# A change to a kernel

A Trainium2 kernel in raw Bass. Each change is traced through the code before it is run; then its result is given, and at the end why.

## The inputs

From the reference program:

~~~python
kernel_name = 'mk_lm_tower_d1_tok_ids1024_r4_0fcf2e'
~~~

The reference program's inputs, by name, type and shape:

~~~text
x: int32 [8, 512]
L0_tok_emb: float32 [8000, 256]
L0_attn_Wk: float32 [256, 1024]
L0_attn_Wv: float32 [256, 1024]
L0_attn_Wo: float32 [1024, 256]
L0_attn_gate: float32 [16, 2]
L0_attn_freqs: float32 [16, 64]
L0_ffn_w1: float32 [1024, 256]
L0_ffn_conv_w: float32 [1024, 1, 3]
L0_ffn_conv_b: float32 [1024]
L0_ffn_w2: float32 [256, 1024]
~~~

## The kernel

This version passes the check below. Parts that the changes do not touch are left out, as marked.

~~~python
from contextlib import ExitStack
import numpy as np
import concourse.bass as bass
from concourse import mybir
F32 = mybir.dt.float32
F16 = mybir.dt.float16
I32 = mybir.dt.int32
U32 = mybir.dt.uint32
ALU = mybir.AluOpType
ACT = mybir.ActivationFunctionType
AX = mybir.AxisListType
P = 128
SEQS, T, D, C = 8, 512, 256, 1024
VOCAB = 8000
TT = T // P
CT = C // P
DT = D // P
ROWS = SEQS * TT
GROUPS = 4
GC = CT // GROUPS
ROUND = 1.5 * 2.0**23
UNIT = 64.0
ROUND_UNIT = ROUND * UNIT
TURN = 2.0 * np.pi
PHASE = 10.0
KEY_SCALE = float(np.float32(PHASE * UNIT / TURN))
SIN_SCALE = float(np.nextafter(np.float32(TURN / UNIT), np.float32(0)))
TURN_HI = np.floor(TURN * 2**12) / 2**12
TURN_LO = float(np.float32(TURN - TURN_HI))
INV_TURN = float(np.float32(1 / TURN))
PI_DOWN = float(np.nextafter(np.float32(np.pi), np.float32(0)))
HALF_PI = float(np.float32(np.pi / 2))
Q16 = 1536.0
LN_EPS = 1e-5
QUANT_EPS = 1e-5
UP = {3: (0, 1, 2), 4: (3, 4, 5), 5: (6, 7, None)}
def up_tiles(j, ffn):
    return UP.get(j, (None,) * 3) if ffn else (None,) * 3
def upto(b, j, per=CT):
    return b * per + (j + 1)
def wait_for(eng, sem, count):
    if isinstance(count, int) and count <= 0:
        return
    eng.wait_ge(sem, count)
def build(nc, tokens, emb, w_key, w_value, w_out, small, w_up, w_down, shape_consts, out):
    with ExitStack() as ctx:
        def sb(name, shape, dt=F32):
            return ctx.enter_context(nc.sbuf_tensor(name, shape, dt))
        def ps(name, shape, dt=F32):
            return ctx.enter_context(nc.psum_tensor(name, shape, dt))
        def sem(name):
            return ctx.enter_context(nc.semaphore(name))
        idx = sb("idx", [P, ROWS], I32)
        h = sb("h", [P, ROWS * D])
        inv_sqrt = sb("inv_sqrt", [P, TT])
        smalls = sb("smalls", [P, CT * 7])
        freq = smalls[:, 0:CT]
        gate = smalls[:, CT:3 * CT].rearrange("p (c g) -> p c g", g=2)
        taps_in = smalls[:, 3 * CT:6 * CT]
        bias = smalls[:, 6 * CT:7 * CT]
        taps = sb("taps", [P, CT * 3])
        key_w = sb("key_w", [P, 2, DT, C], F16)
        value_w = sb("value_w", [P, 2, DT, C], F16)
        out_w = sb("out_w", [P, CT, D])
        up_w = sb("up_w", [P, DT, C], F16)
        down_w = sb("down_w", [P, CT, D], F16)
        ident = sb("ident", [P, P])
        ident16 = sb("ident16", [P, P], F16)
        minus_ident = sb("minus_ident", [P, P])
        minus_ident16 = sb("minus_ident16", [P, P], F16)
        ones = sb("ones", [P, P])
        ones16 = sb("ones16", [P, 1], F16)
        minus_q16 = sb("minus_q16", [1, P], F16)
        down_colsum = sb("down_colsum", [1, D], F16)
        half_pi = sb("half_pi", [P, 1])
        c_eps = sb("c_eps", [P, TT])
        c_minus_half = sb("c_minus_half", [P, TT])
        c_minus_one = sb("c_minus_one", [P, TT])
        rotor = sb("rotor", [P, CT, 2, T])
        stats1 = sb("stats1", [P, TT, 6])
        norm1 = sb("norm1", [P, TT, 2])
        rstd1 = sb("rstd1", [P, 2, TT])
        offset1 = sb("offset1", [P, 2, TT])
        stats2 = sb("stats2", [P, TT, 6])
        norm2 = sb("norm2", [P, TT, 2])
        rstd2 = sb("rstd2", [P, 2, TT])
        offset2 = sb("offset2", [P, 2, TT])
        aggregate_go = sb("aggregate_go", [P, 1])
        h2 = sb("h2", [P, TT, D])
        x_norm = sb("x_norm", [P, TT, D])
        x_parts = sb("x_parts", [P, 2, DT, T], F16)
        xq_parts = sb("xq_parts", [P, 2, DT, T], F16)
        rounded = sb("rounded", [P, T])
        whole = sb("whole", [P, T])
        key = [sb(f"key{i}", [P, 2, T + 1]) for i in range(4)]
        prod = [sb(f"prod{i}", [P, 4, T]) for i in range(2)]
        mem = [sb(f"mem{i}", [P, 4, T + 2]) for i in range(2)]
        rot = sb("rot", [P, 4, T])
        att = [sb(f"att{i}", [P, T]) for i in range(2)]
        hid = sb("hid", [P, CT, T])
        hid_q = [sb(f"hid_q{i}", [P, C], F16) for i in range(2)]
        hid_qt = [sb(f"hid_qt{i}", [P, CT, P], F16) for i in range(2)]
        amax = sb("amax", [P, TT])
        x_unscale = sb("x_unscale", [P, TT])
        x_scale = sb("x_scale", [P, TT])
        hmax = sb("hmax", [P, TT])
        h_unscale = sb("h_unscale", [P, TT])
        h_scale = sb("h_scale", [P, TT])
        out_scale = sb("out_scale", [P, TT])
        abs_sum = sb("abs_sum", [P, 2])
        w_mean = sb("w_mean", [P, 2])
        w_scale = sb("w_scale", [P, 2])
        key_stage = prod[0][:, :, :].rearrange("p a t -> p (a t)")
        value_stage = prod[1][:, :, :].rearrange("p a t -> p (a t)")
        mem_flat = [m[:, :, :].rearrange("p a t -> p (a t)") for m in mem]
        up_stage = mem_flat[0][:, 0:DT * C]
        down_stage = mem_flat[1][:, 0:CT * D]
        pos_row = h2[:, 0:2, :].rearrange("p a d -> p (a d)")
        angles = [rotor[:, g * GC:(g + 1) * GC, 0, :] for g in range(GROUPS)]
        turns = [hid[:, g * GC:(g + 1) * GC, :] for g in range(GROUPS)]
        uv_ps = ps("uv_ps", [P, 2 * T])
        u_ps, v_ps = uv_ps[:, 0:T], uv_ps[:, T:2 * T]
        o_ps = ps("o_ps", [P, TT, D])
        turn_ps = ps("turn_ps", [P, 2 * T])
        hp = [ps(f"hp{i}", [P, T]) for i in range(2)]
        turned_hid = [turn_ps[:, :], uv_ps[:, :]]
        qt_ps = [hp[0][:, :].bitcast(F16), o_ps[:, 0:2, :].rearrange("p a d -> p (a d)").bitcast(F16)]
        down_ps = [hp[1][:, 0:D], o_ps[:, 2, :]]
        def buffer(p, i, buffers):
            return buffers[i % 2 if isinstance(p, int) and p == SEQS - 1 else 0]
        idx_in, key_in, value_in, out_w_in = sem("idx_in"), sem("key_in"), sem("value_in"), sem("out_w_in")
        up_in, down_in, small_in = sem("up_in"), sem("down_in"), sem("small_in")
        encoded = [sem("encoded_first"), sem("encoded_second"), sem("encoded_others")]
        gathered = [sem("gathered_first"), sem("gathered_second"), sem("gathered_others")]
# ... lines 135 to 143 left out
        x_ready, xt_ready, x_hi, x_rest, x_lo = (
            sem("x_ready"), sem("xt_ready"), sem("x_hi"), sem("x_rest"), sem("x_lo"))
        u_ready, v_ready, round_ready, frac_ready = sem("u_ready"), sem("v_ready"), sem("round_ready"), sem("frac_ready")
        whole_ready = sem("whole_ready")
        abs_ready, trig_ready, prod_ready = sem("abs_ready"), sem("trig_ready"), sem("prod_ready")
        scanned, filled, post_ready, pair_ready, att_ready, out_done = (
            sem("scanned"), sem("filled"), sem("post_ready"), sem("pair_ready"), sem("att_ready"), sem("out_done"))
        h2_ready, stats2_ready, norm2_ready, rstd2_step = (
            sem("h2_ready"), sem("stats2_ready"), sem("norm2_ready"), sem("rstd2_step"))
# ... lines 153 to 157 left out
        ht_ready, hscale_step, outscale_ready, hq_ready, qt_ready, qt_copied, down_ready, y_ready = (
            sem("ht_ready"), sem("hscale_step"), sem("outscale_ready"), sem("hq_ready"), sem("qt_ready"),
            sem("qt_copied"), sem("down_ready"), sem("y_ready"))
        out_bank, last_pair, last_turned = sem("out_bank"), sem("last_pair"), sem("last_turned")
        stored = sem("stored")
        def h_tile(b, i, n=1):
            return h[:, bass.ds((b * TT + i) * D, n * D)]
        block = ctx.enter_context(nc.Block())
        @block.sync
# ... lines 167 to 182 left out
            def store(b):
                wait_for(sp, y_ready, upto(b, TT - 1, TT))
                sp.dma_start(out[:, bass.ds(b * TT * D, TT * D)], h_tile(b, 0, TT)).then_inc(stored, 16)
# ... lines 186 to 189 left out
        def _(pool):
            pool.memset(ident[:, :], 0.0).then_inc(idents_cleared, 1)
            pool.memset(ident16[:, :], 0.0).then_inc(idents_cleared, 1)
            pool.memset(minus_ident[:, :], 0.0).then_inc(idents_cleared, 1)
            pool.memset(minus_ident16[:, :], 0.0).then_inc(idents_cleared, 1)
            pool.iota(hid[:, CT - 1, :].bitcast(I32), pattern=[[1, T]], base=0, channel_multiplier=0).then_inc(pos_set, 1)
            def gather(b):
                part = min(b, 2)
                if b <= 2:
                    pool.wait_ge(encoded[part], 16)
                for i in range(b * TT, (b + 1) * TT):
                    pool.indirect_dma_start(
                        out=h[:, i * D:(i + 1) * D], out_offset=None, in_=emb,
                        in_offset=bass.IndirectOffsetOnAxis(ap=idx[:, i:i + 1].bitcast(U32), axis=0),
                        bounds_check=VOCAB - 1, oob_is_err=True, compute_op=ALU.add).then_inc(gathered[part], 16)
            def rsqrt(norm, rstd, step, base):
                shifted, result = rstd[:, 0, :], rstd[:, 1, :]
                pool.tensor_tensor(shifted, norm[:, :, 1], c_eps[:, :], ALU.add).then_inc(step, 1)
                wait_for(pool, step, base + 1)
                pool.tensor_tensor(result, shifted, c_minus_half[:, :], ALU.pow).then_inc(step, 1)
            def scales(norm, rstd, offset, step, base):
                rsqrt(norm, rstd, step, base)
                minus_mean, result = offset[:, 0, :], offset[:, 1, :]
                pool.tensor_tensor(minus_mean, norm[:, :, 0], c_minus_one[:, :], ALU.mult).then_inc(step, 1)
                wait_for(pool, step, base + 3)
                pool.tensor_tensor(result, minus_mean, rstd[:, 1, :], ALU.mult).then_inc(step, 1)
            def norm1_scales(b):
                wait_for(pool, norm1_ready, b + 1)
                wait_for(pool, x_ready, b)
                scales(norm1, rstd1, offset1, rstd1_step, b * 4)
            def norm2_scales(p):
                wait_for(pool, norm2_ready, p + 1)
                scales(norm2, rstd2, offset2, rstd2_step, p * 4)
            pool.wait_ge(idx_in, 16)
            gather(0)
            pool.wait_ge(idents_cleared, 4)
            for m, diagonal in ((ident, 1.0), (ident16, 1.0), (minus_ident, -1.0), (minus_ident16, -1.0)):
                pool.affine_select(out=m[:, :], in_=m[:, :], compare_op=ALU.not_equal, fill=diagonal, base=0,
                                   pattern=[[-1, P]], channel_multiplier=1).then_inc(idents_set, 1)
            pool.wait_ge(consts_set, 1)
            norm1_scales(0)
            for b in range(1, SEQS):
                gather(b)
            def fill(b, j):
                wait_for(pool, scanned, upto(b, j))
                m, q = mem[j % 2], prod[j % 2]
                pool.tensor_tensor(m[:, :, 1:T + 1:2], m[:, :, 0:T:2], q[:, :, 0:T:2], ALU.add).then_inc(filled, 1)
            def add_parts(b, j):
                wait_for(pool, post_ready, upto(b, j))
                pool.tensor_tensor(rot[:, 0:2, :], rot[:, 0:2, :], rot[:, 2:4, :], ALU.add).then_inc(pair_ready, 1)
                wait_for(pool, pair_ready, upto(b, j))
                wait_for(pool, out_done, upto(b, j - 2))
                pool.tensor_tensor(att[j % 2][:, :], rot[:, 0, :], rot[:, 1, :], ALU.add).then_inc(att_ready, 1)
            def sequence(b, ffn, more):
                for j in range(CT):
                    if ffn and j == 0:
                        add_parts(b - 1, CT - 1)
                    fill(b, j)
                    if ffn and j == 1:
                        norm2_scales(b - 1)
                    if more and j == 1:
                        norm1_scales(b + 1)
                    if j > 0:
                        add_parts(b, j - 1)
            sequence(0, False, True)
            with pool.Fori(1, SEQS - 1) as b:
                sequence(b, True, True)
            sequence(SEQS - 1, True, False)
            norm2_scales(SEQS - 1)
        @block.scalar
        def _(act):
            act.preload_act_table_set("silu_and_others")
            act.wait_ge(pos_set, 1)
            act.activation(pos_row[:, :], hid[:, CT - 1, :].bitcast(I32), ACT.Copy).then_inc(pos_ready, 1)
            act.wait_ge(small_in, 16)
            act.wait_ge(pos_ready, 1)
            for g in range(GROUPS):
                for c in range(g * GC, (g + 1) * GC):
                    a = act.activation(rotor[:, c, 0, :], pos_row[:, :], ACT.Copy, scale=freq[:, c:c + 1])
                a.then_inc(angle_ready, 1)
                act.wait_ge(angle_ready, g + 1)
                act.activation(turns[g], angles[g], ACT.Copy, scale=INV_TURN, bias=ROUND).then_inc(turns_rounded, 1)
                act.wait_ge(turns_rounded, g + 1)
                act.activation(turns[g], turns[g], ACT.Copy, bias=-ROUND).then_inc(turns_ready, 1)
            act.wait_ge(key_in, 16)
            act.activation(key_w[:, 0, :, :].rearrange("p k c -> p (k c)"), key_stage, ACT.Copy,
                           scale=KEY_SCALE).then_inc(key_hi, 1)
            def turns_again(g):
                act.wait_ge(angle_step, 2 * (g + 1))
                act.activation(turns[g], angles[g], ACT.Copy, scale=INV_TURN, bias=ROUND).then_inc(turns_rounded, 1)
                act.wait_ge(turns_rounded, GROUPS + g + 1)
                act.activation(turns[g], turns[g], ACT.Copy, bias=-ROUND).then_inc(turns_ready, 1)
            act.wait_ge(zeros_set, 1)
            def rotor_trig(g):
                act.wait_ge(angle_step, 2 * GROUPS + 2 * (g + 1))
                act.activation(turns[g], angles[g], ACT.Abs).then_inc(rotor_abs, 1)
                act.activation(rotor[:, g * GC:(g + 1) * GC, 1, :], angles[g], ACT.Sin).then_inc(rotor_abs, 1)
                act.wait_ge(rotor_abs, 2 * g + 2)
                act.activation(angles[g], turns[g], ACT.Sin, bias=half_pi[:, :], scale=-1.0).then_inc(rotor_ready, 1)
            def normalise(b):
                for i in range(TT):
                    x = act.activation(x_norm[:, i, :], h_tile(b, i), ACT.Identity, scale=rstd1[:, 1, i:i + 1],
                                       bias=offset1[:, 1, i:i + 1])
                x.then_inc(x_ready, 1)
            def split_high(b, k):
                wait_for(act, xt_ready, upto(b, k, DT))
                if k == 0:
                    wait_for(act, v_ready, upto(b, -1))
                act.activation(x_parts[:, 0, k, :], uv_ps[:, k * T:(k + 1) * T], ACT.Copy).then_inc(x_hi, 1)
            def split_low(b, k):
                wait_for(act, x_rest, upto(b, k, DT))
                act.activation(x_parts[:, 1, k, :], uv_ps[:, k * T:(k + 1) * T], ACT.Copy).then_inc(x_lo, 1)
            def normalise2(p):
                wait_for(act, rstd2_step, (p + 1) * 4)
                for i in range(TT):
                    x = act.activation(x_norm[:, i, :], h2[:, i, :], ACT.Identity, scale=rstd2[:, 1, i:i + 1],
                                       bias=offset2[:, 1, i:i + 1])
                x.then_inc(x2_ready, 1)
            def round_x(p):
                wait_for(act, quant_step, p * 4 + 3)
                for i in range(TT):
                    x = act.activation(x_norm[:, i, :], x_norm[:, i, :], ACT.Copy, scale=x_scale[:, i:i + 1], bias=ROUND)
                x.then_inc(quant_step, 1)
            def split_xq_high(p):
                wait_for(act, xqt_ready, p + 1)
                act.activation(xq_parts[:, 0, :, :].rearrange("p k t -> p (k t)"), turn_ps[:, :], ACT.Copy).then_inc(xq_hi, 1)
            def split_xq_low(p):
                wait_for(act, xq_rest, p + 1)
                act.activation(xq_parts[:, 1, :, :].rearrange("p k t -> p (k t)"), turn_ps[:, :], ACT.Copy).then_inc(xq_lo, 1)
            def round_phase(b, j):
                wait_for(act, u_ready, upto(b, j))
                wait_for(act, whole_ready, upto(b, j - 1))
                act.activation(rounded[:, :], u_ps[:, :], ACT.Copy, bias=ROUND_UNIT).then_inc(round_ready, 1)
                wait_for(act, round_ready, upto(b, j))
                wait_for(act, frac_ready, upto(b, j - 1))
                act.activation(whole[:, :], rounded[:, :], ACT.Copy, bias=-ROUND_UNIT).then_inc(whole_ready, 1)
            def trig(b, j):
                k = key[j % 4]
                wait_for(act, post_ready, upto(b, j - 4))
                wait_for(act, frac_ready, upto(b, j))
                act.activation(k[:, 0, 1:T + 1], u_ps[:, :], ACT.Abs).then_inc(abs_ready, 1)
                act.activation(k[:, 1, 1:T + 1], u_ps[:, :], ACT.Sin, scale=SIN_SCALE)
                wait_for(act, abs_ready, upto(b, j))
                act.activation(k[:, 0, 1:T + 1], k[:, 0, 1:T + 1], ACT.Sin, bias=half_pi[:, :],
                               scale=-SIN_SCALE).then_inc(trig_ready, 1)
            def conv_mid(p, i):
                wait_for(act, up_ready, upto(p, i))
                act.activation(hid[:, i, :], hp[i % 2][:, :], ACT.Copy, scale=taps[:, 3 * i + 1:3 * i + 2]).then_inc(mid_ready, 1)
            def silu(p, i):
                wait_for(act, conv_ready, upto(p, i))
                act.activation(hid[:, i, :], hid[:, i, :], ACT.Silu, bias=bias[:, i:i + 1]).then_inc(hid_ready, 1)
            def quantise(p, i):
                wait_for(act, hscale_step, upto(p, i, TT) * 3)
                if i >= 2:
                    wait_for(act, qt_ready, upto(p, i - 2, TT))
                act.activation(hid_q[i % 2][:, :], buffer(p, i, turned_hid), ACT.Copy, bias=Q16,
                               scale=h_scale[:, i:i + 1]).then_inc(hq_ready, 1)
            def copy_qt(p, i):
                wait_for(act, qt_ready, upto(p, i, TT))
                if i >= 2:
                    wait_for(act, down_ready, upto(p, i - 2, TT))
                act.activation(hid_qt[i % 2][:, :, :].rearrange("p c t -> p (c t)"), buffer(p, i, qt_ps),
                               ACT.Copy).then_inc(qt_copied, 1)
            def sequence(b, ffn, more):
                p = b - 1
                for j in range(CT):
                    first, second, third = up_tiles(j, ffn)
                    before_third = up_tiles(j - 1, ffn)[2]
                    next_first = up_tiles(j + 1, ffn)[0]
                    if ffn and j == 6:
                        copy_qt(p, 0)
                        quantise(p, 1)
                    if more and j == 3:
                        wait_for(act, rstd1_step, (b + 2) * 4)
                    if j < CT - 1:
                        round_phase(b, j + 1)
                        if ffn and j == 2:
                            round_x(p)
                        if before_third is not None:
                            silu(p, before_third)
                        if second is not None:
                            conv_mid(p, second)
                        if first is not None:
                            silu(p, first)
                        trig(b, j + 1)
                        if ffn and j == 2:
                            split_xq_high(p)
                            split_xq_low(p)
                    elif more:
                        split_high(b + 1, 0)
                        if ffn:
                            copy_qt(p, 2)
                        split_low(b + 1, 0)
                        split_high(b + 1, 1)
                        split_low(b + 1, 1)
                        if ffn:
                            quantise(p, 3)
                        round_phase(b + 1, 0)
                        if ffn:
                            copy_qt(p, 3)
                        trig(b + 1, 0)
                    else:
                        copy_qt(p, 2)
                        quantise(p, 3)
                        copy_qt(p, 3)
                    if third is not None:
                        conv_mid(p, third)
                    if second is not None:
                        silu(p, second)
                    if not ffn and j in (0, 2, 4):
                        rotor_trig(j // 2 + 1)
                    if more and j == 3:
                        normalise(b + 1)
                    if ffn and j == 1:
                        normalise2(p)
                    if next_first is not None:
                        conv_mid(p, next_first)
                    if ffn and j == 5:
                        quantise(p, 0)
                    if ffn and j == 6:
                        copy_qt(p, 1)
                        quantise(p, 2)
# ... lines 412 to 419 left out
            act.wait_ge(value_in, 16)
            act.activation(value_w[:, 0, :, :].rearrange("p k c -> p (k c)"), value_stage, ACT.Copy,
                           scale=UNIT).then_inc(value_hi, 1)
            turns_again(2)
# ... lines 424 to 427 left out
            act.wait_ge(colsum_ready, 1)
            act.activation(down_colsum[:, :], hp[1][0:1, 0:D], ACT.Copy).then_inc(colsum_set, 1)
            sequence(0, False, True)
            with act.Fori(1, SEQS - 1) as b:
# ... lines 432 to 436 left out
            for k in range(DT):
                act.wait_ge(last_turned, k + 1)
                act.activation(xq_parts[:, 0, k, :], turn_ps[:, k * T:(k + 1) * T], ACT.Copy).then_inc(xq_hi, 1)
            for i in range(CT):
                conv_mid(last, i)
# ... lines 442 to 450 left out
        def _(pe):
# ... lines 452 to 455 left out
            def turn_half(dest, k):
                for i in range(TT):
                    tr = pe.matmul(dest[:, k * T + i * P:k * T + (i + 1) * P], x_norm[:, i, k * P:(k + 1) * P],
                                   ident[:, :], is_transpose=True, start=i == 0, stop=False, skip_group_check=True)
                return tr
            def take_off(dest, parts, k):
                return pe.matmul(dest[:, k * T:(k + 1) * T], minus_ident16[:, :], parts[:, 0, k, :], start=False,
                                 stop=True, skip_group_check=True)
            def turn_tokens(b, k):
                if k == 0:
                    wait_for(pe, x_ready, b + 1)
                    wait_for(pe, trig_ready, upto(b, -1))
                else:
                    wait_for(pe, prod_ready, upto(b, -1))
                turn_half(uv_ps, k).then_inc(xt_ready, 1)
            def take_off_high(b, k):
                wait_for(pe, x_hi, upto(b, k, DT))
                take_off(uv_ps, x_parts, k).then_inc(x_rest, 1)
            def project(ps_tile, weights, j, signal, more=False):
                n = 0
                for w, x in ((0, 0), (1, 0), (0, 1)):
                    for k in range(DT):
                        mm = pe.matmul(ps_tile[:, :], weights[:, w, k, j * P:(j + 1) * P], x_parts[:, x, k, :],
                                       start=n == 0, stop=n == 3 * DT - 1 and not more,
                                       skip_group_check=more)
                        n += 1
                mm.then_inc(signal, 1)
            def project_key(b, j):
                if j == 0:
                    wait_for(pe, x_lo, upto(b, -1, DT) + DT)
                wait_for(pe, trig_ready, upto(b, j - 1))
                project(u_ps, key_w, j, u_ready, more=True)
            def project_value(b, j):
                wait_for(pe, prod_ready, upto(b, j - 1))
                project(v_ps, value_w, j, v_ready)
            def drop_turns(b, j):
                wait_for(pe, whole_ready, upto(b, j))
                pe.matmul(u_ps[:, :], minus_ident[:, :], whole[:, :], start=False, stop=True,
                          skip_group_check=True).then_inc(frac_ready, 1)
            def project_out(b, j):
                wait_for(pe, att_ready, upto(b, j))
                if j == 0:
                    wait_for(pe, h2_ready, b)
                for i in range(TT):
                    mm = pe.matmul(o_ps[:, i, :], att[j % 2][:, i * P:(i + 1) * P], out_w[:, j, :],
                                   start=j == 0 and i % 2 == 0, stop=j == CT - 1, skip_group_check=True)
                    if isinstance(b, int) and b == SEQS - 1 and j == CT - 1 and i % 2 == 1:
                        mm.then_inc(out_bank, 1)
                if not (isinstance(b, int) and b == SEQS - 1 and j == CT - 1):
                    mm.then_inc(out_done, 1)
            def turn_xq(p):
                wait_for(pe, xq_ready, p + 1)
                turn_half(turn_ps, 0)
                turn_half(turn_ps, 1).then_inc(xqt_ready, 1)
            def take_off_xq(p):
                wait_for(pe, xq_hi, p + 1)
                take_off(turn_ps, xq_parts, 0)
                take_off(turn_ps, xq_parts, 1).then_inc(xq_rest, 1)
            def up(p, i):
                if i == 0:
                    wait_for(pe, xq_lo, p + (DT if isinstance(p, int) and p == SEQS - 1 else 1))
                if i >= 2:
                    wait_for(pe, conv_ready, upto(p, i - 2))
                for x in range(2):
                    for k in range(DT):
                        mm = pe.matmul(hp[i % 2][:, :], up_w[:, k, i * P:(i + 1) * P], xq_parts[:, x, k, :],
                                       start=x == 0 and k == 0, stop=x == 1 and k == DT - 1)
                mm.then_inc(up_ready, 1)
            def turn_hid(p, i):
                two = isinstance(p, int) and p == SEQS - 1
                if i == 0:
                    wait_for(pe, hid_ready, upto(p, CT - 1))
                elif not two:
                    wait_for(pe, hq_ready, upto(p, i - 1, TT))
                elif i >= 2:
                    wait_for(pe, hq_ready, upto(p, i - 2, TT))
                for c in range(CT):
                    tr = pe.transpose(buffer(p, i, turned_hid)[:, c * P:(c + 1) * P], hid[:, c, i * P:(i + 1) * P],
                                      ident[:, :])
                tr.then_inc(ht_ready, 1)
            def turn_q(p, i):
                two = isinstance(p, int) and p == SEQS - 1
                wait_for(pe, hq_ready, upto(p, i, TT))
                if i >= (2 if two else 1):
                    wait_for(pe, qt_copied, upto(p, i - (2 if two else 1), TT))
                for c in range(CT):
                    tr = pe.transpose(buffer(p, i, qt_ps)[:, c * P:(c + 1) * P], hid_q[i % 2][:, c * P:(c + 1) * P],
                                      ident16[:, :])
                tr.then_inc(qt_ready, 1)
            def down(p, i):
                two = isinstance(p, int) and p == SEQS - 1
                wait_for(pe, qt_copied, upto(p, i, TT))
                if i == 0:
                    wait_for(pe, conv_ready, upto(p, CT - 1))
                elif not two or i >= 2:
                    wait_for(pe, y_ready, upto(p, i - (2 if two else 1), TT))
                for c in range(CT):
                    pe.matmul(buffer(p, i, down_ps), hid_qt[i % 2][:, c, :], down_w[:, c, :], start=c == 0, stop=False)
                pe.matmul(buffer(p, i, down_ps), minus_q16[:, :], down_colsum[:, :], start=False,
                          stop=True).then_inc(down_ready, 1)
            def sequence(b, ffn, more):
                p = b - 1
                for j in range(CT):
                    _, second, third = up_tiles(j, ffn)
                    next_first = up_tiles(j + 1, ffn)[0]
                    if ffn and j == 6:
                        turn_hid(p, 1)
                        turn_q(p, 0)
                    if j < CT - 1:
                        project_key(b, j + 1)
                        if second is not None:
                            up(p, second)
                        if ffn and j == 1:
                            project_out(p, CT - 1)
                        project_value(b, j + 1)
                        if ffn and j == 6:
                            down(p, 0)
                        drop_turns(b, j + 1)
                        if ffn and j == 2:
                            turn_xq(p)
                            take_off_xq(p)
                    else:
                        if ffn:
                            turn_hid(p, 3)
                        if more:
                            turn_tokens(b + 1, 0)
                        if ffn:
                            turn_q(p, 2)
                        if more:
                            take_off_high(b + 1, 0)
                            turn_tokens(b + 1, 1)
                            take_off_high(b + 1, 1)
                        if ffn:
                            down(p, 2)
                        if more:
                            project_key(b + 1, 0)
                        if ffn:
                            turn_q(p, 3)
                        if more:
                            project_value(b + 1, 0)
                            drop_turns(b + 1, 0)
                        if ffn:
                            down(p, 3)
                    if third is not None:
                        up(p, third)
                    if ffn and j == 6:
                        turn_hid(p, 2)
                        turn_q(p, 1)
                    if ffn and j == 5:
                        turn_hid(p, 0)
                    if j >= 2:
                        project_out(b, j - 2)
                    elif ffn and j == 0:
                        project_out(p, CT - 2)
                    if next_first is not None:
                        up(p, next_first)
                    if ffn and j == 6:
                        down(p, 1)
# ... lines 614 to 647 left out
        def _(dve):
# ... lines 649 to 653 left out
            dve.memset(minus_q16[:, :], -Q16)
            for k in key:
                dve.memset(k[:, :, 0:1], 0.0)
            dve.memset(half_pi[:, :], HALF_PI).then_inc(zeros_set, 1)
# ... lines 658 to 670 left out
            def subtract_turns(g, n, parts):
                dve.wait_ge(turns_ready, n + 1)
                for k, part in enumerate(parts):
                    if k:
                        dve.wait_ge(angle_step, 2 * n + k)
                    dve.scalar_tensor_tensor(angles[g], turns[g], -part, angles[g], ALU.mult, ALU.add).then_inc(angle_step, 1)
            def subtract_again(g):
                subtract_turns(g, GROUPS + g, (TURN,))
                dve.wait_ge(angle_step, 2 * (GROUPS + g) + 1)
                dve.tensor_scalar(angles[g], angles[g], PI_DOWN, -PI_DOWN, ALU.min, ALU.max).then_inc(angle_step, 1)
            def split_weights(w, stage, scale, high):
                dve.wait_ge(high, 1)
                dve.scalar_tensor_tensor(w[:, 1, :, :].rearrange("p k c -> p (k c)"), stage, scale,
                                         w[:, 0, :, :].rearrange("p k c -> p (k c)"), ALU.mult,
                                         ALU.subtract).then_inc(weights_split, 1)
            subtract_turns(0, 0, (TURN_HI, TURN_LO))
            dve.wait_ge(up_in, 16)
            dve.tensor_reduce(abs_sum[:, 0:1], up_stage, AX.X, ALU.add, apply_absolute_value=True).then_inc(abs_summed, 1)
            subtract_turns(1, 1, (TURN_HI, TURN_LO))
            statistics(0)
            subtract_turns(2, 2, (TURN_HI, TURN_LO))
            subtract_turns(3, 3, (TURN_HI, TURN_LO))
            split_weights(key_w, key_stage, KEY_SCALE, key_hi)
            dve.wait_ge(down_in, 16)
            dve.tensor_reduce(abs_sum[:, 1:2], down_stage, AX.X, ALU.add, apply_absolute_value=True).then_inc(abs_summed, 1)
            subtract_again(0)
            dve.wait_ge(abs_total, 1)
            dve.tensor_scalar(w_mean[:, :], hp[0][:, 0:2], 1.0 / (C * D), QUANT_EPS, ALU.mult, ALU.max).then_inc(w_step, 1)
            dve.wait_ge(w_step, 1)
            dve.reciprocal(w_scale[:, :], w_mean[:, :]).then_inc(w_step, 1)
            dve.tensor_scalar(taps[:, :], taps_in, w_mean[:, 0:1], None, ALU.mult)
            dve.wait_ge(w_step, 2)
            for n, stage in enumerate((up_stage, down_stage)):
                dve.tensor_scalar(stage, stage, w_scale[:, n:n + 1], 1.0, ALU.mult, ALU.min).then_inc(w_step, 1)
            for n, stage in enumerate((up_stage, down_stage)):
                dve.wait_ge(w_step, 3 + n)
                dve.tensor_scalar(stage, stage, -1.0, ROUND, ALU.max, ALU.add).then_inc(w_step, 1)
            subtract_again(1)
            for n, (stage, w) in enumerate(((up_stage, up_w[:, :, :].rearrange("p k c -> p (k c)")),
                                            (down_stage, down_w[:, :, :].rearrange("p c d -> p (c d)")))):
                dve.wait_ge(w_step, 5 + n)
                dve.tensor_scalar(w, stage, ROUND, None, ALU.subtract).then_inc(ternary, 1)
            split_weights(value_w, value_stage, UNIT, value_hi)
            dve.wait_ge(ternary, 2)
            for m in mem:
                z = dve.memset(m[:, :, 0:1], 0.0)
            subtract_again(2)
            subtract_again(3)
            def products(b, j):
                q, k = prod[j % 2], key[j % 4]
                if isinstance(b, int) and b == 0 and j % GC == 0:
                    dve.wait_ge(rotor_ready, j // GC + 1)
                v = v_ps[:, :].rearrange("p (a t) -> p a t", a=1).broadcast_to([P, 2, T])
                wait_for(dve, v_ready, upto(b, j))
                wait_for(dve, filled, upto(b, j - 2))
                dve.tensor_tensor(q[:, 0:2, :], v, rotor[:, j, :, :], ALU.mult)
                wait_for(dve, trig_ready, upto(b, j))
                dve.tensor_tensor(q[:, 2:4, :], v, k[:, :, 0:T], ALU.mult).then_inc(prod_ready, 1)
            def scans(b, j):
                q, m = prod[j % 2], mem[j % 2]
                wait_for(dve, prod_ready, upto(b, j))
                wait_for(dve, post_ready, upto(b, j - 2))
                for s in range(4):
                    r = dve.tensor_tensor_scan(m[:, s, 2:T + 2:2], q[:, s, 0:T:2], q[:, s, 1:T:2], 0.0, ALU.add, ALU.add)
                r.then_inc(scanned, 1)
            def rotate_back(b, j):
                m, k = mem[j % 2], key[j % 4]
                wait_for(dve, filled, upto(b, j))
                wait_for(dve, att_ready, upto(b, j - 1))
                dve.scalar_tensor_tensor(rot[:, 0:2, :], m[:, 0:2, 1:T + 1], gate[:, j, 0:1], rotor[:, j, :, :],
                                         ALU.mult, ALU.mult)
                dve.scalar_tensor_tensor(rot[:, 2:4, :], m[:, 2:4, 1:T + 1], gate[:, j, 1:2], k[:, :, 1:T + 1],
                                         ALU.mult, ALU.mult).then_inc(post_ready, 1)
            def residual(p):
                final = isinstance(p, int) and p == SEQS - 1
                if not final:
                    wait_for(dve, out_done, upto(p, CT - 1))
                for i in range(TT):
                    if final and i % 2 == 0:
                        dve.wait_ge(out_bank, i // 2 + 1)
                    r = dve.scalar_tensor_tensor(h2[:, i, :], o_ps[:, i, :], inv_sqrt[:, i:i + 1], h_tile(p, i),
                                                 ALU.mult, ALU.add)
                r.then_inc(h2_ready, 1)
                wait_for(dve, h2_ready, p + 1)
                for i in range(TT):
                    r = dve.bn_stats(stats2[:, i, :], h2[:, i, :])
                r.then_inc(stats2_ready, 1)
                wait_for(dve, stats2_ready, p + 1)
                dve.memset(aggregate_go[:, :], 0.0)
                for i in range(TT):
                    r = dve.bn_aggr(norm2[:, i, :], stats2[:, i, :])
                r.then_inc(norm2_ready, 1)
            def scale_x(p):
                wait_for(dve, x2_ready, p + 1)
                dve.tensor_reduce(amax[:, :], x_norm[:, :, :], AX.X, ALU.max, apply_absolute_value=True).then_inc(quant_step, 1)
                wait_for(dve, quant_step, p * 4 + 1)
                dve.tensor_scalar(x_unscale[:, :], amax[:, :], QUANT_EPS, 1.0 / 127.0, ALU.max, ALU.mult).then_inc(quant_step, 1)
                wait_for(dve, quant_step, p * 4 + 2)
                dve.reciprocal(x_scale[:, :], x_unscale[:, :]).then_inc(quant_step, 1)
            def unscale_x(p):
                wait_for(dve, quant_step, p * 4 + 4)
                for i in range(TT):
                    r = dve.tensor_scalar(x_norm[:, i, :], x_norm[:, i, :], ROUND, x_unscale[:, i:i + 1], ALU.subtract, ALU.mult)
                r.then_inc(xq_ready, 1)
            def side_taps(p, i):
                wait_for(dve, mid_ready, upto(p, i))
                dve.scalar_tensor_tensor(hid[:, i, 1:T], hp[i % 2][:, 0:T - 1], taps[:, 3 * i:3 * i + 1], hid[:, i, 1:T],
                                         ALU.mult, ALU.add).then_inc(left_ready, 1)
                wait_for(dve, left_ready, upto(p, i))
                dve.scalar_tensor_tensor(hid[:, i, 0:T - 1], hp[i % 2][:, 1:T], taps[:, 3 * i + 2:3 * i + 3],
                                         hid[:, i, 0:T - 1], ALU.mult, ALU.add).then_inc(conv_ready, 1)
            def hid_scale(p, i):
                n = (p * TT + i) * 3
                wait_for(dve, ht_ready, upto(p, i, TT))
                dve.tensor_reduce(hmax[:, i:i + 1], buffer(p, i, turned_hid), AX.X, ALU.max,
                                  apply_absolute_value=True).then_inc(hscale_step, 1)
                wait_for(dve, hscale_step, n + 1)
                dve.tensor_scalar(h_unscale[:, i:i + 1], hmax[:, i:i + 1], QUANT_EPS, 1.0 / 127.0, ALU.max,
                                  ALU.mult).then_inc(hscale_step, 1)
                wait_for(dve, hscale_step, n + 2)
                dve.reciprocal(h_scale[:, i:i + 1], h_unscale[:, i:i + 1]).then_inc(hscale_step, 1)
                dve.tensor_scalar(out_scale[:, i:i + 1], h_unscale[:, i:i + 1], w_mean[:, 1:2], None,
                                  ALU.mult).then_inc(outscale_ready, 1)
            def finish(p, i):
                wait_for(dve, outscale_ready, upto(p, i, TT))
                wait_for(dve, down_ready, upto(p, i, TT))
                dve.scalar_tensor_tensor(h_tile(p, i), buffer(p, i, down_ps), out_scale[:, i:i + 1], h2[:, i, :], ALU.mult,
                                         ALU.add).then_inc(y_ready, 1)
            def sequence(b, ffn, more):
                p = b - 1
                for j in range(CT):
                    first, second, third = up_tiles(j, ffn)
                    if j > 0 or not ffn:
                        products(b, j)
                    if ffn and j == 2:
                        scale_x(p)
                    if ffn and j == 0:
                        rotate_back(p, CT - 1)
                    if first is not None and j > 3:
                        side_taps(p, first)
                    if ffn and j == 6:
                        hid_scale(p, 1)
                    if ffn and j == 7:
                        finish(p, 1)
                        hid_scale(p, 3)
                    scans(b, j)
                    if ffn and j == 2:
                        unscale_x(p)
                    if first is not None and j == 3:
                        side_taps(p, first)
                    if second is not None:
                        side_taps(p, second)
                    if ffn and j == 1:
                        residual(p)
                    if more and j == 0:
                        statistics(b + 1)
                    if j > 0:
                        rotate_back(b, j - 1)
                    if ffn and j == 6:
                        finish(p, 0)
                    if third is not None:
                        side_taps(p, third)
                    if ffn and j == 5:
                        hid_scale(p, 0)
                    if ffn and j == 6:
                        hid_scale(p, 2)
                    if ffn and j == 7:
                        finish(p, 2)
                    if j == 7 and more:
                        products(b + 1, 0)
                    if ffn and j == 7:
                        finish(p, 3)
            sequence(0, False, True)
            dve.wait_ge(gathered[2], 16 * TT * (SEQS - 2))
            with dve.Fori(1, SEQS - 1) as b:
                sequence(b, True, True)
            sequence(SEQS - 1, True, False)
            last = SEQS - 1
            rotate_back(last, CT - 1)
            dve.wait_ge(post_ready, upto(last, CT - 1))
            dve.tensor_tensor(rot[:, 0:2, :], rot[:, 0:2, :], rot[:, 2:4, :], ALU.add).then_inc(last_pair, 1)
            dve.wait_ge(last_pair, 1)
            dve.wait_ge(out_done, upto(last, CT - 3))
            dve.tensor_tensor(att[(CT - 1) % 2][:, :], rot[:, 0, :], rot[:, 1, :], ALU.add).then_inc(att_ready, 1)
            residual(last)
            scale_x(last)
            unscale_x(last)
            for k in range(DT):
                dve.wait_ge(xq_hi, last + 1 + k)
                dve.tensor_tensor(xq_parts[:, 1, k, :], turn_ps[:, k * T:(k + 1) * T], xq_parts[:, 0, k, :],
                                  ALU.subtract).then_inc(xq_lo, 1)
            for i in range(CT):
                side_taps(last, i)
            hid_scale(last, 0)
            hid_scale(last, 1)
            for i in range(TT):
                if i < TT - 2:
                    hid_scale(last, i + 2)
                finish(last, i)
def shape_constants():
    pos = np.arange(T, dtype=np.float32)[:, None]
    i = np.arange(D)
    denom = np.power(np.float32(10000.0), (2 * (i // 2)).astype(np.float32) / np.float32(D)).astype(np.float32)
    angle = (pos / denom).astype(np.float32)
    enc = np.where(i % 2 == 0, np.sin(angle), np.cos(angle)).astype(np.float32)
    enc = enc.reshape(TT, P, D).transpose(1, 0, 2).reshape(P, TT * D)
    inv = (1.0 / (UNIT * np.sqrt(np.arange(1, T + 1, dtype=np.float64)))).astype(np.float32).reshape(TT, P).T
    return np.ascontiguousarray(np.concatenate([enc, inv], axis=1))
def kernel(x, L0_tok_emb, L0_attn_Wk, L0_attn_Wv, L0_attn_Wo, L0_attn_gate, L0_attn_freqs, L0_ffn_w1,
           L0_ffn_conv_w, L0_ffn_conv_b, L0_ffn_w2):
    import concourse.bacc as bacc
    from concourse.bass_utils import run_bass_kernel_spmd
    def rows_to_partitions(a, tiles):
        a = np.asarray(a)
        return a.reshape(tiles, P, -1).transpose(1, 0, 2).reshape(P, -1)
    head = C // np.asarray(L0_attn_freqs).shape[0]
    small = np.concatenate([
        rows_to_partitions(np.asarray(L0_attn_freqs).reshape(C, 1), CT),
        rows_to_partitions(np.repeat(np.asarray(L0_attn_gate), head, axis=0), CT),
        rows_to_partitions(np.asarray(L0_ffn_conv_w).reshape(C, 3), CT),
        rows_to_partitions(np.asarray(L0_ffn_conv_b).reshape(C, 1), CT)], axis=1)
# ... lines 892 to 904 left out
    args = [nc.dram_tensor(k, v.shape, mybir.dt.from_np(v.dtype), kind="ExternalInput").ap() for k, v in arrays.items()]
    result = nc.dram_tensor("result", (P, ROWS * D), F32, kind="ExternalOutput").ap()
    build(nc, *args, result)
    r = run_bass_kernel_spmd(nc, [arrays], core_ids=[0])
    got = r.results[0]["result"]
    return got.reshape(P, SEQS, TT, D).transpose(1, 2, 0, 3).reshape(SEQS, T, D)
~~~

## The check

Each version is built for the chip and then run in the instruction-level simulator with its race detector on. The run must end, and the outputs must be finite and agree with the reference within bounds. A version can fail by a data race, a semaphore race, a deadlock, NaN or inf, wrong values, a read of memory that it has not written, or a refusal by the build. The simulator fills memory that was never written with NaN and refuses most reads of bytes that still belong to an earlier tile. The race detector takes semaphore waits and drains, with what follows from them, as order. Queue order serves between TensorE's matmuls and transposes, except in the row-tile case below; on another engine it does not order a compute instruction's write after an earlier compute instruction's read, whatever the distance. It also counts as data races, when nothing orders them, two engines on one PSUM bank and 32-partition quadrant, reads included; two matmuls from different row tiles of one tiling mode into one bank and quadrant; and two Pool instructions in which different Q7 cores both read or both write the same 16 partitions, the cores being counted from each operand's start partition. A wait on an engine's compute instruction covers its earlier compute instructions. Most reads of SBUF or PSUM bytes last written under another tensor's name are refused, padding included.

## Change 1, to the kernel above

~~~diff
--- before.py
+++ after.py
@@ -33,6 +33,12 @@
 Q16 = 1536.0
 LN_EPS = 1e-5
 QUANT_EPS = 1e-5
+KEYS = 3
+def key_buffer(j):
+    return j % KEYS
+def key_before(j):
+    earlier = [i for i in range(j - CT, j) if i % CT % KEYS == j % KEYS and (i >= 0) == (j >= KEYS)]
+    return max(earlier)
 UP = {3: (0, 1, 2), 4: (3, 4, 5), 5: (6, 7, None)}
 def up_tiles(j, ffn):
     return UP.get(j, (None,) * 3) if ffn else (None,) * 3
@@ -90,12 +96,11 @@
         x_norm = sb("x_norm", [P, TT, D])
         x_parts = sb("x_parts", [P, 2, DT, T], F16)
         xq_parts = sb("xq_parts", [P, 2, DT, T], F16)
-        rounded = sb("rounded", [P, T])
         whole = sb("whole", [P, T])
-        key = [sb(f"key{i}", [P, 2, T + 1]) for i in range(4)]
+        key = [sb(f"key{i}", [P, 2, T + 1]) for i in range(KEYS)]
         prod = [sb(f"prod{i}", [P, 4, T]) for i in range(2)]
         mem = [sb(f"mem{i}", [P, 4, T + 2]) for i in range(2)]
-        rot = sb("rot", [P, 4, T])
+        rot = [sb(f"rot{i}", [P, 4, T]) for i in range(2)]
         att = [sb(f"att{i}", [P, T]) for i in range(2)]
         hid = sb("hid", [P, CT, T])
         hid_q = [sb(f"hid_q{i}", [P, C], F16) for i in range(2)]
@@ -236,10 +241,11 @@
                 pool.tensor_tensor(m[:, :, 1:T + 1:2], m[:, :, 0:T:2], q[:, :, 0:T:2], ALU.add).then_inc(filled, 1)
             def add_parts(b, j):
                 wait_for(pool, post_ready, upto(b, j))
-                pool.tensor_tensor(rot[:, 0:2, :], rot[:, 0:2, :], rot[:, 2:4, :], ALU.add).then_inc(pair_ready, 1)
+                r = rot[j % 2]
+                pool.tensor_tensor(r[:, 0:2, :], r[:, 0:2, :], r[:, 2:4, :], ALU.add).then_inc(pair_ready, 1)
                 wait_for(pool, pair_ready, upto(b, j))
                 wait_for(pool, out_done, upto(b, j - 2))
-                pool.tensor_tensor(att[j % 2][:, :], rot[:, 0, :], rot[:, 1, :], ALU.add).then_inc(att_ready, 1)
+                pool.tensor_tensor(att[j % 2][:, :], r[:, 0, :], r[:, 1, :], ALU.add).then_inc(att_ready, 1)
             def sequence(b, ffn, more):
                 for j in range(CT):
                     if ffn and j == 0:
@@ -318,14 +324,13 @@
                 act.activation(xq_parts[:, 1, :, :].rearrange("p k t -> p (k t)"), turn_ps[:, :], ACT.Copy).then_inc(xq_lo, 1)
             def round_phase(b, j):
                 wait_for(act, u_ready, upto(b, j))
-                wait_for(act, whole_ready, upto(b, j - 1))
-                act.activation(rounded[:, :], u_ps[:, :], ACT.Copy, bias=ROUND_UNIT).then_inc(round_ready, 1)
+                wait_for(act, frac_ready, upto(b, j - 1))
+                act.activation(whole[:, :], u_ps[:, :], ACT.Copy, bias=ROUND_UNIT).then_inc(round_ready, 1)
                 wait_for(act, round_ready, upto(b, j))
-                wait_for(act, frac_ready, upto(b, j - 1))
-                act.activation(whole[:, :], rounded[:, :], ACT.Copy, bias=-ROUND_UNIT).then_inc(whole_ready, 1)
+                act.activation(whole[:, :], whole[:, :], ACT.Copy, bias=-ROUND_UNIT).then_inc(whole_ready, 1)
             def trig(b, j):
-                k = key[j % 4]
-                wait_for(act, post_ready, upto(b, j - 4))
+                k = key[key_buffer(j)]
+                wait_for(act, post_ready, upto(b, key_before(j)))
                 wait_for(act, frac_ready, upto(b, j))
                 act.activation(k[:, 0, 1:T + 1], u_ps[:, :], ACT.Abs).then_inc(abs_ready, 1)
                 act.activation(k[:, 1, 1:T + 1], u_ps[:, :], ACT.Sin, scale=SIN_SCALE)
@@ -717,7 +722,7 @@
             subtract_again(2)
             subtract_again(3)
             def products(b, j):
-                q, k = prod[j % 2], key[j % 4]
+                q, k = prod[j % 2], key[key_buffer(j)]
                 if isinstance(b, int) and b == 0 and j % GC == 0:
                     dve.wait_ge(rotor_ready, j // GC + 1)
                 v = v_ps[:, :].rearrange("p (a t) -> p a t", a=1).broadcast_to([P, 2, T])
@@ -734,12 +739,13 @@
                     r = dve.tensor_tensor_scan(m[:, s, 2:T + 2:2], q[:, s, 0:T:2], q[:, s, 1:T:2], 0.0, ALU.add, ALU.add)
                 r.then_inc(scanned, 1)
             def rotate_back(b, j):
-                m, k = mem[j % 2], key[j % 4]
+                m, k = mem[j % 2], key[key_buffer(j)]
                 wait_for(dve, filled, upto(b, j))
-                wait_for(dve, att_ready, upto(b, j - 1))
-                dve.scalar_tensor_tensor(rot[:, 0:2, :], m[:, 0:2, 1:T + 1], gate[:, j, 0:1], rotor[:, j, :, :],
+                wait_for(dve, att_ready, upto(b, j - 2))
+                r = rot[j % 2]
+                dve.scalar_tensor_tensor(r[:, 0:2, :], m[:, 0:2, 1:T + 1], gate[:, j, 0:1], rotor[:, j, :, :],
                                          ALU.mult, ALU.mult)
-                dve.scalar_tensor_tensor(rot[:, 2:4, :], m[:, 2:4, 1:T + 1], gate[:, j, 1:2], k[:, :, 1:T + 1],
+                dve.scalar_tensor_tensor(r[:, 2:4, :], m[:, 2:4, 1:T + 1], gate[:, j, 1:2], k[:, :, 1:T + 1],
                                          ALU.mult, ALU.mult).then_inc(post_ready, 1)
             def residual(p):
                 final = isinstance(p, int) and p == SEQS - 1
@@ -804,8 +810,6 @@
                         products(b, j)
                     if ffn and j == 2:
                         scale_x(p)
-                    if ffn and j == 0:
-                        rotate_back(p, CT - 1)
                     if first is not None and j > 3:
                         side_taps(p, first)
                     if ffn and j == 6:
@@ -837,6 +841,7 @@
                     if ffn and j == 7:
                         finish(p, 2)
                     if j == 7 and more:
+                        rotate_back(b, CT - 1)
                         products(b + 1, 0)
                     if ffn and j == 7:
                         finish(p, 3)
@@ -848,10 +853,11 @@
             last = SEQS - 1
             rotate_back(last, CT - 1)
             dve.wait_ge(post_ready, upto(last, CT - 1))
-            dve.tensor_tensor(rot[:, 0:2, :], rot[:, 0:2, :], rot[:, 2:4, :], ALU.add).then_inc(last_pair, 1)
+            r = rot[(CT - 1) % 2]
+            dve.tensor_tensor(r[:, 0:2, :], r[:, 0:2, :], r[:, 2:4, :], ALU.add).then_inc(last_pair, 1)
             dve.wait_ge(last_pair, 1)
             dve.wait_ge(out_done, upto(last, CT - 3))
-            dve.tensor_tensor(att[(CT - 1) % 2][:, :], rot[:, 0, :], rot[:, 1, :], ALU.add).then_inc(att_ready, 1)
+            dve.tensor_tensor(att[(CT - 1) % 2][:, :], r[:, 0, :], r[:, 1, :], ALU.add).then_inc(att_ready, 1)
             residual(last)
             scale_x(last)
             unscale_x(last)
~~~

### Trace

1. The diff by hunk.
 - Constants: `KEYS = 3`, with `key_buffer` and `key_before`.
 - Buffers: `rounded` goes, `key` shrinks from 4 to 3 tiles, `rot` becomes two tiles.
 - Pool `add_parts`: uses `rot[j % 2]`.
 - Scalar `round_phase`: both activations now write `whole`; the `whole_ready` wait goes and the `frac_ready` wait moves ahead.
 - Scalar `trig`: buffer `key[key_buffer(j)]`, wait on `post_ready` for `key_before(j)`.
 - Vector `products`: new key index.
 - Vector `rotate_back`: new key index, `rot[j % 2]`, and the wait on `att_ready` drops from `j - 1` to `j - 2`.
 - Vector `sequence`: `rotate_back(p, CT - 1)` leaves slot 0 and appears in slot 7 before `products(b + 1, 0)`.
 - Vector tail: uses `rot[1]`.

2. Space. Bytes per partition, through the small constants (`idx`, `h`, weights, identities, `c_*`): 68,870. `rotor` gives 101,638. Statistics and `aggregate_go` give 102,026. `h2`, `x_norm`, `x_parts`, `xq_parts` give 118,410. `whole` 2,048, `key` 3 × 4,104, `prod` 16,384, `mem` 16,448, `rot` 16,384 give 181,986. `att`, `hid`, `hid_q`, `hid_qt` give 210,658, and the last small tensors 210,794. The Trainium skill's SBUF page puts the usable size at about 208 KiB, which is 212,992. About 2.1 KB remains, more than the padding of the small tensors would take at 32 bytes each. It fits.

3. `key_before` by hand. j=0: candidates -8, -5, -2, result -2 (tile 6 of the previous sequence, buffer 0). j=1: -1 (tile 7, buffer 1). j=2: -3 (tile 5, buffer 2). j=3..7: 0, 1, 2, 3, 4. Each is the latest earlier user of that buffer. `rotate_back` is the last reader of a key tile and counts `post_ready` once per tile in order, 8 per sequence, so `upto(b, key_before(j))` names the right count. Column 0 of each tile is still cleared by `for k in key`.

4. Is `whole` overwritten while TensorE reads it? `round_phase(b, j)` waits `frac_ready` for j-1, which is raised by the `drop_turns` matmul that read `whole`. That matmul itself waited `whole_ready` j-1, so the removed wait follows. The in-place second activation waits `round_ready`. Writer and reader are both ordered; closed.

5. Can the tighter `trig` waits hang? `trig(b, 3)` in Scalar slot 2 needs `rotate_back(b, 0)`, Vector slot 1, which sits behind `residual(p)`. That needs `out_done` of (p, 7), issued by TensorE in slot 1 after `att_ready` from Pool slot 0. None of these needs Scalar slot 2. `trig(b + 1, 0)` in slot 7 needs `rotate_back(b, 6)`, Vector slot 7, behind `finish(p, 1)` and `hid_scale(p, 3)`. Those need `down(p, 1)` and `turn_hid(p, 3)`, which rest on Scalar's slot 6 `copy_qt(p, 1)` and `quantise(p, 2)`. `trig(b + 1, 1)` needs `rotate_back(b, 7)`, already issued before `products(b + 1, 0)`. No cycle.

6. The moved `rotate_back(b, 7)` needs `filled` (b, 7) and `att_ready` (b, 5). Pool's slot 7 begins with `fill(b, 7)`, and `add_parts(b, 5)` is in slot 6, waiting on `out_done` of (b, 3) from TensorE slot 5. All come without the later Vector work. Sequences 0 to 6 run it through `more`, sequence 7 in the tail: 64 in all, so the counts hold.

7. Is `rot[j % 2]` reused too soon? Its last reader is the second add of `add_parts(b, j - 2)`, which raises `att_ready`; the new wait is for exactly that count. With eight tiles per sequence the parity carries across sequences. In the tail, `rot[1]` was read by `add_parts(7, 5)`, covered by `att_ready` 62. The buffer is closed.

8. The old wait on j-1 may have ordered more than the buffer. `att_ready` is raised by Pool in `add_parts`, and, for the last tile, by Vector: `att[(CT - 1) % 2]` … `.then_inc(att_ready, 1)`. Are these two writers of one semaphore still in order?
 Pool's `sequence(7, ...)` ends with `fill(7, 7)` and then `add_parts(7, 6)`, whose second add raises `att_ready` from 62 to 63. Vector's tail add is meant to raise it from 63 to 64. Before, `rotate_back(7, 7)` waited `upto(7, 6)` = 63, so Vector followed Pool. Now it waits `upto(7, 5)` = 62.

9. Does some other Vector wait restore that? `filled` at 64 comes from `fill(7, 7)`, which precedes `add_parts(7, 6)` on Pool and says nothing of it. `post_ready` at 64 and `last_pair` are Vector's own. `out_done` waits `upto(last, CT - 3)`, that is (7, 5), count 62: the matmuls of tile 5, which wait `att_ready` 62 only. None of them passes through Pool's increment to 63. `residual(last)` comes after the tail add.

10. The consequence. `project_out(7, 6)` waits `att_ready` ≥ 63 and reads `att[0]`, written by Pool's `add_parts(7, 6)`. With the value at 62, Vector's increment may arrive first and meet that wait, while Pool is still writing `att[0]`. Two unordered increments from different engines can satisfy the same wait. The caller is in left-out TensorE lines, but the printed `project_out` carries the wait, and its tile 6 must be projected. The same hole leaves the read of `att[0]` unordered with Pool's write, a data race of the same origin.

11. Remaining places. `mem` reuse still rests on `post_ready` j-2 in `scans`, and `prod` reuse on `filled` j-2 in `products`. The tail's reading of `rot[1]` follows `post_ready` 64 and `last_pair`. Two left-out Vector ranges and parts of the Scalar and TensorE code are not judged.

12. Forecast. Space, buffers and progress hold. The one fault is at the last sequence, where the weakened wait in `rotate_back` also separated Pool's and Vector's increments of `att_ready`. It does not depend on which engine is quicker for a detector that takes waits and drains, with what follows from them, as order. It should be reported as a semaphore race, with the data race on `att[0]` behind it.

Verdict before the run: it fails with a semaphore race (chance of passing: 4 in 100).

### Result

The version failed with a semaphore race.

~~~text
SemaphoreRace: DVE (I-3108) increments semaphore 154:att_ready from 63 to 64 and is not ordered after PE (I-2119)'s wait for it >= 63, which can be met by Pool (I-453) (incremented it to 63) and also by this update: on hardware the wait may pass after either.
~~~

## Trying a fix

Steps 8 to 10 hold: DVE I-3108 is Vector's tail increment to 64, Pool I-453 is `add_parts(7, 6)` raising 63, and PE I-2119 is `project_out(7, 6)` waiting for 63. Vector must wait for 63 before that increment; only the tail needs it, so `rotate_back` keeps `j - 2`.

~~~diff
--- before.py
+++ after.py
@@ -858,4 +858,5 @@
             dve.wait_ge(last_pair, 1)
             dve.wait_ge(out_done, upto(last, CT - 3))
+            dve.wait_ge(att_ready, upto(last, CT - 2))
             dve.tensor_tensor(att[(CT - 1) % 2][:, :], r[:, 0, :], r[:, 1, :], ALU.add).then_inc(att_ready, 1)
             residual(last)
~~~

The new wait puts Vector's increment to 64 after Pool's increment to 63, so only Pool can meet TensorE's wait for 63, and `att[0]` is then complete. Pool reaches 63 through `post_ready` 63 and `out_done` 61, neither of which needs the tail, so no cycle appears. Counts and space stay as they were. The remaining risk is a second fault behind the first, for instance in left-out lines; the key, `rot` and `whole` waits recount cleanly. Chance of passing: 93 in 100.

The patched version passed the check.

The run confirms that one added wait removes the reported race and that nothing behind it fails the check; it was not run on a chip. The patch cures the fault. It gives up only the overlap of Vector's last add with Pool's `add_parts(7, 6)`; `rotate_back(7, 7)` and the first tail add keep the looser wait. That PE I-2119 is `project_out(7, 6)` is likely, since its call is in left-out lines. The printed code shows no other place to mend.

## Why change 1 failed

The rule, which the message itself applies: an increment that a `>=` wait did not count, but that can also meet it, must be ordered after that wait, or after the increments that the wait counted. Before the change, `rotate_back(7, 7)` supplied the second order through its `upto(b, j - 1)`, although that wait was there for the single `rot` tile.

A chip could be harmed: the Trainium skill's architecture page says that engines run independently and meet only through semaphores, so the matmul could read `att[0]` while Pool still writes it. That outcome was not run.

The trace in hindsight. Steps 8 to 10 decided it and hold. Step 10 took the caller of `project_out(7, 6)` from left-out TensorE lines; the message confirms a TensorE wait for that count without naming the function. The data race on `att[0]` in step 10 is not in the patched version: once Vector waits, that count implies Pool's write.

To carry over. When a second buffer lets a wait be loosened, list every engine that increments that semaphore: where the last increment comes from another engine, check that some remaining wait still orders it after the earlier ones.
